# A change to a kernel

A Trainium2 kernel in Tile. Each change is traced through the code before it is run; then its result is given, and at the end why.

## The inputs

The reference program's inputs, by name, type and shape:

~~~text
L0_attn_x: float32 [4, 1024, 256]
L0_attn_wq: float32 [256, 256]
L0_attn_bq: float32 [256]
L0_attn_wk: float32 [256, 256]
L0_attn_bk: float32 [256]
L0_attn_wv: float32 [256, 256]
L0_attn_bv: float32 [256]
L0_attn_wo: float32 [256, 256]
L0_attn_bo: float32 [256]
L0_ffn_wqkv: float32 [2, 256, 1536]
L0_ffn_q_scale: float32 [2, 64]
L0_ffn_k_scale: float32 [2, 64]
L0_ffn_wo: float32 [2, 512, 256]
L0_ffn_ln_g: float32 [2, 256]
L0_ffn_ln_b: float32 [2, 256]
L0_ffn_w1: float32 [2, 256, 1364]
L0_ffn_b1: float32 [2, 1364]
L0_ffn_w2: float32 [2, 682, 256]
L0_ffn_b2: float32 [2, 256]
~~~

## The kernel

This version passes the check below. Parts that the changes do not touch are left out, as marked.

~~~python
from contextlib import ExitStack
import numpy as np
import concourse.bass as bass
import concourse.tile as tile
from concourse import mybir
from concourse._compat import with_exitstack
from concourse.masks import make_identity
F32 = mybir.dt.float32
AF = mybir.ActivationFunctionType
ALU = mybir.AluOpType
AX = mybir.AxisListType
PSUM = bass.MemoryType.PSUM
P = 128
B, T, D = 4, 1024, 256
NW = T // P
NT = B * NW
EPS = 1e-5
NEG = -1.0e30
H, HD, STRIP = 16, 16, 32
NC4 = H // 4
ONE = HD
VW = HD + 1
ASCALE = 0.25
DEPTH, LH, LD = 2, 8, 64
INNER = LH * LD
HID = 682
NF = 6
REST = HID - (NF - 1) * P
N1 = 2 * NF - 1
HALF = D // 2
GRP = 4
SEGQ, SEGK, NSEG = 2 * LH, 2 * LH + 4, 2 * LH + 8
FAST = (4, 2)
NCOL = 4 + DEPTH * (4 + N1)
@with_exitstack
def kernel_body(
# ... lines 37 to 45 left out
    rope: bass.AP,
    scales: bass.AP,
    wqkv: bass.AP,
    wlo: bass.AP,
    w1: bass.AP,
    w2: bass.AP,
    out: bass.AP,
):
    nc = tc.nc
    const = ctx.enter_context(tc.tile_pool(name="const", bufs=1))
    y_sb = const.tile([P, NT, D], F32, name="y_sb")
    keep = ctx.enter_context(tc.tile_pool(name="keep", bufs=1, space=bass.MemoryType.DRAM))
    x_keep = keep.tile([B, P, NW, D], F32, name="x_keep")
    la = ctx.enter_context(tc.tile_pool(name="la", bufs=1))
    actx = ExitStack()
    xpool = actx.enter_context(tc.tile_pool(name="xpool", bufs=2))
    xs = {}
    def load_x(b, t0, t1):
        if t0 == 0:
            xs[b] = xpool.tile([P, NW, D], F32, tag="x", name=f"x_{b}")
        nc.sync.dma_start(
            xs[b][:, t0:t1, :], x[b, t0 * P : t1 * P, :].rearrange("(t p) d -> p t d", p=P),
        )
    load_x(0, 0, NW // 2)
    load_x(0, NW // 2, NW)
    layer = {}
    def load_attn(l):
        wqkv_sb = la.tile([P, 2, 3 * INNER], F32, tag="wqkv", name=f"wqkv_{l}")
        nc.sync.dma_start(wqkv_sb, wqkv[l].rearrange("(c p) n -> p c n", p=P))
        layer.setdefault(l, {}).update(wqkv=wqkv_sb)
    def load_tab(l, i):
        if i == 0:
            sc_sb = la.tile([P, 1, 4 * LD], F32, tag="sc", name=f"sc_{l}")
            nc.sync.dma_start(sc_sb, scales[l : l + 1].partition_broadcast(P))
            layer.setdefault(l, {}).update(sc=sc_sb)
        tab = la.tile([P, GRP, 4 * LD], F32, tag=f"tab{i}", name=f"tab{i}_{l}")
        rows = rope[i * GRP * P : (i + 1) * GRP * P, :]
        nc.sync.dma_start(tab, rows.rearrange("(w p) n -> p w n", p=P))
        layer[l]["flat", i] = tab
        layer[l]["tab", i] = tab.rearrange("p w (a s d) -> p w a s d", a=2, s=2)
    def scale_tab(l, i):
        tab = layer[l]["flat", i]
        nc.gpsimd.tensor_tensor(
            tab, tab, layer[l]["sc"].to_broadcast([P, GRP, 4 * LD]), ALU.mult
        )
    def load_out(l):
        wlo_sb = la.tile([P, NC4, D], F32, tag="wlo", name=f"wlo_{l}")
        nc.sync.dma_start(wlo_sb, wlo[l].rearrange("(c p) n -> p c n", p=P))
        layer[l].update(wlo=wlo_sb)
    cols_sb = const.tile([P, NCOL], F32, name="cols_sb")
    rows_sb = const.tile([P, DEPTH, D], F32, name="rows_sb")
    ident = const.tile([P, P], F32, name="ident")
    make_identity(nc, ident)
    mhalf = const.tile([P, 16], F32, name="mhalf")
    nc.gpsimd.memset(mhalf, -0.5)
    zero = const.tile([P, 1], F32, name="zero")
    nc.gpsimd.memset(zero, 0.0)
    def masked(m, pattern, mult):
        nc.gpsimd.memset(m, 0.0)
        nc.gpsimd.affine_select(
            out=m, in_=m, compare_op=ALU.is_ge, fill=NEG, base=0, pattern=[[pattern, P]],
            channel_multiplier=mult,
        )
    mask_w = const.tile([P, 3 * P], F32, name="mask_w")
# ... lines 110 to 112 left out
    def rstd(pool, var, n, name):
        ve = pool.tile([P, NW], F32, tag="ve", name=f"ve_{name}")
        nc.vector.tensor_scalar_add(ve[:, 0:n], var, EPS)
        rs = pool.tile([P, NW], F32, tag="rs", name=f"rs_{name}")
        nc.gpsimd.tensor_tensor(rs[:, 0:n], ve[:, 0:n], mhalf[:, 0:n], ALU.pow)
        return rs
    with actx:
        aw = actx.enter_context(tc.tile_pool(name="aw", bufs=1))
        a1 = actx.enter_context(tc.tile_pool(name="a1", bufs=1))
        a2 = actx.enter_context(tc.tile_pool(name="a2", bufs=2))
        a3 = actx.enter_context(tc.tile_pool(name="a3", bufs=3))
        a5 = actx.enter_context(tc.tile_pool(name="a5", bufs=5))
        a8 = actx.enter_context(tc.tile_pool(name="a8", bufs=6))
        pat = actx.enter_context(tc.tile_pool(name="pat", bufs=3, space=PSUM))
        pas = actx.enter_context(tc.tile_pool(name="pas", bufs=3, space=PSUM))
        pa1 = actx.enter_context(tc.tile_pool(name="pa1", bufs=2, space=PSUM))
        def one(name):
            return pa1.tile([P, 512], F32, tag="one", name=name)
        mask_c = aw.tile([P, 512], F32, name="mask_c")
        nc.gpsimd.memset(mask_c, 0.0)
        masked(mask_c[:, 384:512], -1, 1)
        wq_sb = aw.tile([P, 2, D], F32, name="wq_sb")
        wk_sb = aw.tile([P, 2, D], F32, name="wk_sb")
        wv_sb = aw.tile([P, 2, D], F32, name="wv_sb")
        wo_sb = aw.tile([P, 2, D], F32, name="wo_sb")
        nc.sync.dma_start(wq_sb, wq.rearrange("(c p) n -> p c n", p=P))
        nc.sync.dma_start(wk_sb, wk.rearrange("(c p) n -> p c n", p=P))
        nc.sync.dma_start(cols_sb, cols)
        nc.sync.dma_start(wv_sb, wv.rearrange("(c p) n -> p c n", p=P))
        rows_c = aw.tile([P, 2, D], F32, name="rows_c")
        nc.sync.dma_start(rows_c, rows[0:2].partition_broadcast(P))
        nc.sync.dma_start(rows_sb, rows[2:].partition_broadcast(P))
        nc.sync.dma_start(wo_sb, wo.rearrange("(c p) n -> p c n", p=P))
        v_sb = []
        for i in range(2):
            v_sb.append(aw.tile([P, NW, H * VW + HD], F32, name=f"v_sb{i}"))
        qbuf = [aw.tile([P, T], F32, name=f"qbuf{i}") for i in range(3)]
        kbuf = [aw.tile([P, T], F32, name=f"kbuf{i}") for i in range(4)]
        nmax = []
        for i in range(NW):
            m = aw.tile([P, 4, STRIP], F32, name=f"nmax{i}")
            nmax.append(m)
        def clear():
            nc.gpsimd.memset(qbuf[1], 0.0)
            nc.gpsimd.memset(kbuf[1], 1.0)
            for v in v_sb:
                nc.gpsimd.memset(v[:, :, H * VW :], 0.0)
                nc.gpsimd.memset(
                    v[:, :, 0 : H * VW].rearrange("p k (h s) -> p k h s", s=VW)[
                        :, :, :, ONE : ONE + 1
                    ],
                    1.0,
                )
            nc.gpsimd.memset(qbuf[2], 0.0)
            for i in (2, 3):
                nc.gpsimd.memset(kbuf[i], 1.0)
        NCH = B * NC4
        UNITS_T = [(0, kt) for kt in range(4)] + [(1, kt) for kt in range(8)]
        UNITS_M = (
# ... lines 172 to 174 left out
        NU = 12
        WARM = 26
        LAG = 2
        stats, xnTs, qTms, dense, avs_, mxs = {}, {}, {}, {}, {}, {}
        qTs, kTs = (lambda n: qbuf[n % 3]), (lambda n: kbuf[n % 4])
        def norm(b, t0=0, t1=NW):
            if t0 == 0:
                xnTs[b] = a1.tile([P, 2, T], F32, tag="xnT", name=f"xnT_{b}")
            mv = a5.tile([P, NW, 2], F32, tag="mv", name=f"mv_{b}_{t0}")
            for t in range(t0, t1):
                st = a2.tile([P, 6], F32, tag="st", name=f"st_{b}_{t}")
                nc.vector.bn_stats(st, xs[b][:, t, :])
                nc.vector.bn_aggr(mv[:, t, :], st)
            rs = rstd(a5, mv[:, t0:t1, 1], t1 - t0, f"a{b}_{t0}")
            for t in range(t0, t1):
                stats[b, "t", t] = (mv[:, t, 0:1], rs[:, t - t0 : t - t0 + 1])
        def prep_x(b, t2):
            for t in (2 * t2, 2 * t2 + 1):
                xn = a3.tile([P, D], F32, tag="xn", name=f"xn_{b}_{t}")
                mean, rs = stats.pop((b, "t", t))
                nc.vector.tensor_scalar(xn, xs[b][:, t, :], mean, rs, ALU.subtract, ALU.mult)
                stats[b, "xn", t] = xn
        def prep_a(b, t2):
            pt = one(f"pxn_{b}_{t2}")
            for i in range(2):
                xn = stats.pop((b, "xn", 2 * t2 + i))
                for c in range(2):
                    o = c * 256 + i * P
                    nc.tensor.transpose(pt[:, o : o + P], xn[:, c * P : (c + 1) * P], ident)
            nc.scalar.copy(
                xnTs[b][:, :, t2 * 256 : (t2 + 1) * 256], pt.rearrange("p (c n) -> p c n", c=2)
            )
        def prep_b(b, t2):
            pv = one(f"pv_{b}_{t2}")
            for i in range(2):
                t = 2 * t2 + i
                for c in range(2):
                    nc.tensor.matmul(
                        pv[:, i * D : (i + 1) * D], lhsT=xnTs[b][:, c, t * P : (t + 1) * P],
                        rhs=wv_sb[:, c, :], start=(c == 0), stop=(c == 1),
                    )
            for i in range(2):
                nc.vector.tensor_tensor(
                    v_sb[b % 2][:, 2 * t2 + i, 0 : H * VW].rearrange("p (h s) -> p h s", s=VW)[
                        :, :, 0:HD
                    ],
                    pv[:, i * D : (i + 1) * D].rearrange("p (h d) -> p h d", h=H),
                    rows_c[:, 0, :].rearrange("p (h d) -> p h d", h=H),
                    ALU.add,
                )
            xb = xs[b][:, 2 * t2 : 2 * t2 + 2, :]
            nc.gpsimd.tensor_tensor(
                xb, xb, rows_c[:, 1:2, :].to_broadcast([P, 2, D]), ALU.add
            )
        def project(b, d, which, h):
            if h == 0:
                dense[b, d, which] = a1.tile(
                    [P, T], F32, tag=f"dense{which}", name=f"dense{which}_{b}_{d}"
                )
            dst, wt = dense[b, d, which], (wq_sb, wk_sb)[which]
            pp = one(f"pp_{b}_{d}_{which}_{h}")
            ts = slice(h * 256, (h + 1) * 256)
            for k in range(2):
                nc.tensor.matmul(
                    pp[:, 0:256], lhsT=wt[:, k, d * P : (d + 1) * P], rhs=xnTs[b][:, k, ts],
                    start=(k == 0), stop=(k == 1),
                )
            nc.scalar.activation(
                dst[:, ts], pp[:, 0:256], AF.Identity,
                bias=cols_sb[:, which * 2 + d : which * 2 + d + 1],
            )
        def spread(n, h, kq=nc.sync):
            b, c = divmod(n, NC4)
            ts = slice(h * 512, (h + 1) * 512)
            for which, dst in enumerate((qTs(n), kTs(n))):
                for j in range(4):
                    r = (c % 2) * 64 + j * HD
                    (kq if which else nc.sync).dma_start(
                        dst[STRIP * j : STRIP * j + HD, ts],
                        dense[b, c // 2, which][r : r + HD, ts],
                    )
        def pair(n, u, pr):
# ... lines 257 to 259 left out
            th = () if first else range(4) if final else (2 * pr, 2 * pr + 1)
            sh = () if final else range(4) if first else (2 - 2 * pr, 3 - 2 * pr)
            def bank(pool, h):
                p, tag = ((pat, "t"), (pas, "s"))[pool]
                return p.tile([P, 512], F32, tag=tag, name=f"{'ts'[pool]}_{n}_{u}_{h}")
            todo = []
            if th:
                qb, kt = UNITS_T[u]
                c0 = max(0, kt * P - qb * 512)
                ts = {h: bank(final and h % 2, h) for h in th}
                for j, h in enumerate(th):
                    r = slice(32 * h, 32 * h + 32)
                    todo.append((j, 0, ts[h][:, c0:512], kTs(n)[r, kt * P : (kt + 1) * P],
                                 qTms[n][r, qb * 512 + c0 : (qb + 1) * 512]))
            if sh:
# ... lines 275 to 277 left out
                w = k1 - k0
                diag = k1 == (i + 1) * P and piece == i // 4
                ss = {h: bank(not (first and h % 2), h) for h in sh}
                for j, h in enumerate(sh):
                    r = slice(32 * h, 32 * h + 32)
                    todo.append((j, 1, ss[h][:, 0:w], qTs(n + 1)[r, i * P : (i + 1) * P],
                                 kTs(n + 1)[r, k0:k1]))
            for j, _, o, lhsT, rhs in sorted(todo, key=lambda x: x[:2]):
                nc.tensor.matmul(o, lhsT=lhsT, rhs=rhs, start=True, stop=True)
            if sh:
                if i >= 4 and piece == 0 and pr == 0:
                    mxs[n + 1, i] = a5.tile([P, 4, 2], F32, tag="mx", name=f"mx_{n + 1}_{i}")
                for h in sh:
                    if i >= 4:
                        acc = mxs[n + 1, i][:, h, piece : piece + 1]
                    else:
                        acc = nmax[i][:, h, ONE : ONE + 1]
                    if diag:
                        junk = a2.tile([P, 512], F32, tag="junk", name=f"junk_{n}_{u}_{h}")
                        nc.vector.tensor_tensor_reduce(
                            out=junk[:, 0:w], in0=ss[h][:, 0:w], in1=mask_c[:, 512 - w : 512],
                            scale=1.0, scalar=-3.0e38, op0=ALU.add, op1=ALU.max, accum_out=acc,
                        )
                    else:
                        nc.vector.tensor_reduce(acc, ss[h][:, 0:w], AX.X, ALU.max)
                if piece and (pr or first):
                    nc.vector.tensor_reduce(
                        nmax[i][:, :, ONE], mxs.pop((n + 1, i)), AX.X, ALU.max
                    )
            for h in th:
                if h % 2 == 0:
                    et = a8.tile([P, 2, 512], F32, tag="et", name=f"et_{n}_{u}_{h}")
                nc.scalar.activation(et[:, h % 2, c0:512], ts[h][:, c0:512], AF.Exp, scale=ASCALE)
                if h % 2 == 0:
                    continue
                if kt >= 4 * qb:
                    d = et[:, :, c0 : c0 + P]
                    nc.gpsimd.affine_select(
                        out=d, in_=d, compare_op=ALU.is_ge, fill=0.0, base=0,
                        pattern=[[0, 2], [1, P]], channel_multiplier=-1,
                    )
                if h == 1:
                    avs_[n, u] = ([], c0)
                avs_[n, u][0].append(et)
        def put_maxima(n, qb):
            if qb == 0:
                qTms[n] = a2.tile([P, T], F32, tag="qTm", name=f"qTm_{n}")
            pm = one(f"pm_{n}_{qb}")
            for i in range(4):
                nc.tensor.transpose(
                    pm[:, i * P : (i + 1) * P],
                    nmax[4 * qb + i].rearrange("p j s -> p (j s)"), ident,
                )
            qs = slice(qb * 512, (qb + 1) * 512)
            nc.vector.tensor_tensor(qTms[n][:, qs], qTs(n)[:, qs], pm, ALU.subtract)
        def products(n, u):
            qb, kt = UNITS_T[u]
            b, c = divmod(n, NC4)
            if kt == 0:
                avs_[n, "acc"] = one(f"av_{n}_{qb}")
            av = avs_[n, "acc"]
            ets, c0 = avs_.pop((n, u))
            for j in range(4):
                nc.tensor.matmul(
                    av[32 * j : 32 * j + 32, c0:512],
                    lhsT=v_sb[b % 2][:, kt, VW * (4 * c + j) : VW * (4 * c + j) + STRIP],
                    rhs=ets[j // 2][:, j % 2, c0:512],
                    start=(kt == 0), stop=(kt == 4 * qb + 3),
                )
            if kt == 4 * qb + 3:
                avs = a2.tile([P, 512], F32, tag="avs", name=f"avs_{n}_{qb}")
                nc.scalar.copy(avs, av)
                avs_[n, "out", qb] = avs
        def put_out(n, qb):
            b, c = divmod(n, NC4)
            avs = avs_.pop((n, "out", qb))
            po = one(f"po_{n}_{qb}")
            for i in range(4):
                nc.tensor.transpose(po[:, i * P : (i + 1) * P], avs[:, i * P : (i + 1) * P], ident)
            po4 = po.rearrange("p (t j s) -> p t j s", t=4, j=4)
            rec = a2.tile([P, 4, 4, 1], F32, tag="rec", name=f"rec_{n}_{qb}")
            nc.vector.reciprocal(rec, po4[:, :, :, ONE : ONE + 1])
            t0 = b * NW + 4 * qb
            nc.vector.tensor_tensor(
                y_sb[:, t0 : t0 + 4, c * 64 : (c + 1) * 64].rearrange(
                    "p t (j d) -> p t j d", j=4
                ),
                po4[:, :, :, 0:HD], rec.to_broadcast([P, 4, 4, HD]), ALU.mult,
            )
        oTs = {}
        def out_a(b, t2):
            pt = one(f"pot_{b}_{t2}")
            for i in range(2):
                for c in range(2):
                    o = (2 * i + c) * P
                    nc.tensor.transpose(
                        pt[:, o : o + P], y_sb[:, b * NW + 2 * t2 + i, c * P : (c + 1) * P], ident
                    )
            oTs[b, t2] = a2.tile([P, 2, 2, P], F32, tag="oT", name=f"oT_{b}_{t2}")
            nc.scalar.copy(oTs[b, t2].rearrange("p i c n -> p (i c n)"), pt)
        def out_b(b, t2):
            pr = one(f"pr_{b}_{t2}")
            oT = oTs.pop((b, t2))
            for i in range(2):
                for c in range(2):
                    nc.tensor.matmul(
                        pr[:, i * D : (i + 1) * D], lhsT=oT[:, i, c, :], rhs=wo_sb[:, c, :],
                        start=(c == 0), stop=(c == 1),
                    )
            t0 = 2 * t2
            xt = xs[b][:, t0 : t0 + 2, :]
            nc.vector.tensor_tensor(xt, pr.rearrange("p (i d) -> p i d", i=2), xt, ALU.add)
            mv = a2.tile([P, 2, 2], F32, tag="mvo", name=f"mvo_{b}_{t2}")
            for i in range(2):
                st = a2.tile([P, 6], F32, tag="sto", name=f"sto_{b}_{t2}_{i}")
                nc.vector.bn_stats(st, xs[b][:, t0 + i, :])
                nc.vector.bn_aggr(mv[:, i, :], st)
            rs = rstd(a2, mv[:, :, 1], 2, f"o{b}_{t2}")
            stats[b, t2] = (mv, rs)
        def out_c(b, t2):
            mv, rs = stats.pop((b, t2))
            for i in range(2):
                t = 2 * t2 + i
                nc.vector.tensor_scalar(
                    y_sb[:, b * NW + t, :], xs[b][:, t, :], mv[:, i, 0:1], rs[:, i : i + 1],
                    ALU.subtract, ALU.mult,
                )
            if t2 == 3:
                nc.sync.dma_start(x_keep[b], xs.pop(b))
                if b + 2 < B:
                    load_x(b + 2, 0, NW)
        def fillers(n):
            b, c = divmod(n, NC4)
            f = [[] for _ in range(NU)]
            def put(u, fn, *a):
                f[u].append((fn, a))
            def spreads(u, h):
                put(u, spread, n + 2, h)
                put(u, spread, n + 3, h)
            def outs(ob, t2, u):
                put(u, out_a, ob, t2)
                put(u + 1, out_b, ob, t2)
                if u + 2 < NU:
                    put(u + 2, out_c, ob, t2)
            def quarters(pb, d, first, *slots):
                for i, u in enumerate(slots):
                    put(u, project, pb, d, (first + i) % 2, (first + i) // 2)
            put(1, put_maxima, n, 1)
            if n >= 1:
                put(2, put_out, n - 1, 1)
            more = b + 1 < B
            if c == 0:
                if b == 0:
                    put(0, prep_b, 0, 2)
                    put(3, prep_b, 0, 3)
                    quarters(0, 1, 1, 2, 4, 5, 6, 7, 8, 9)
                    spreads(6, 0)
                else:
                    put(0, out_c, b - 1, 1)
                    quarters(b, 1, 4, 0, 7, 8, 9)
                    spreads(3, 0)
                    outs(b - 1, 2, 3)
                    outs(b - 1, 3, 5)
                spreads(9, 1)
            if c == 1 and more:
                for t2, u in enumerate((3, 5, 7, 9)):
                    put((0, 3, 5, 7)[t2], norm, b + 1, 2 * t2, 2 * t2 + 2)
                    put(u - 1, prep_x, b + 1, t2)
                    put(u, prep_a, b + 1, t2)
                    put(u + 1, prep_b, b + 1, t2)
            if c == 2 and more:
                quarters(b + 1, 0, 0, 0, 3, 4, 5, 6, 7, 8, 9)
                spreads(5, 0)
                spreads(9, 1)
            if c == 3:
                if more:
                    quarters(b + 1, 1, 0, 0, 3, 4, 5)
                put(6, put_out, n, 0)
                if n + 1 < NCH:
                    put(7, put_maxima, n + 1, 0)
                outs(b, 0, 8)
                outs(b, 1, 10)
            else:
                if c != 1:
                    put(10, put_maxima, n + 1, 0)
                put(11, put_out, n, 0)
            return f
        with tc.manual_schedule(
            engines={
# ... lines 467 to 469 left out
        ):
            warm = one("warm")
            for _ in range(WARM):
                nc.tensor.matmul(warm[:, 0:P], lhsT=ident, rhs=ident, start=True, stop=True)
            nc.gpsimd.memset(qbuf[0], 0.0)
            nc.gpsimd.memset(kbuf[0], 1.0)
            norm(0, 0, NW // 2)
            for m in nmax:
                nc.gpsimd.memset(m, 0.0)
            for t2 in range(2):
                prep_x(0, t2)
                prep_a(0, t2)
            for i in range(4):
                project(0, 0, i % 2, i // 2)
            spread(0, 0, nc.scalar)
            norm(0, NW // 2, NW)
            for t2 in range(2, 4):
                prep_x(0, t2)
                prep_a(0, t2)
            clear()
            for i in range(2):
                project(0, 0, i, 2)
            for n in range(-1, NCH):
                if n >= 0:
                    f = fillers(n)
                else:
                    f = [[] for _ in range(NU)]
                    f[0] = [(project, (0, 0, i, 3)) for i in range(2)]
                    f[0] += [(spread, (0, 1, nc.scalar)), (spread, (1, 0)), (spread, (1, 1))]
                    f[3] = [(load_x, (1, 0, NW))]
                    f[5] = [(put_maxima, (0, 0))]
                    f[7] = [(prep_b, (0, 0))]
                    f[9] = [(prep_b, (0, 1))]
                    f[11] = [(project, (0, 1, 0, 0))]
                if n == 1:
# ... lines 505 to 511 left out
                for u in range(NU):
                    pair(n, u, 0)
                    m, w = (n, u - LAG) if u >= LAG else (n - 1, u - LAG + NU)
                    if m >= 0:
                        products(m, w)
                    if n % NC4 == 1 and u == 8:
                        put_maxima(n + 1, 0)
                    pair(n, u, 1)
                    for fn, a in f[u]:
                        fn(*a)
            for w in range(LAG, 0, -1):
                products(NCH - 1, NU - w)
            out_c(B - 1, 1)
            put_out(NCH - 1, 1)
            for fn in (out_a, out_b, out_c):
                for t2 in (2, 3):
                    fn(B - 1, t2)
    lw = ctx.enter_context(tc.tile_pool(name="lw", bufs=1))
    f1 = ctx.enter_context(tc.tile_pool(name="f1", bufs=1))
    f2 = ctx.enter_context(tc.tile_pool(name="f2", bufs=2))
    f3 = ctx.enter_context(tc.tile_pool(name="f3", bufs=3))
    f4 = ctx.enter_context(tc.tile_pool(name="f4", bufs=4))
    f5 = ctx.enter_context(tc.tile_pool(name="f5", bufs=5))
    ps = ctx.enter_context(tc.tile_pool(name="ps", bufs=8, space=PSUM))
    def one(name):
        return ps.tile([P, 512], F32, tag="one", name=name)
    NG = NW // GRP
# ... lines 539 to 543 left out
    N = len(wins)
    state, ffn = {}, {}
    ring_sb = f1.tile([P, 3 * NSEG * P + 2 * 4 * P], F32, name="ring_sb")
    ring = ring_sb[:, 0 : 3 * NSEG * P].rearrange("p (s k n) -> p s k n", s=3, k=NSEG)
    edges = ring_sb[:, 3 * NSEG * P :].rearrange("p (b k n) -> p b k n", b=2, k=4)
    turned = f1.tile([P, NSEG, 4, 32], F32, name="turned")
    nc.gpsimd.memset(turned, 0.0)
    def fast(n):
        return n < FAST[0] or n >= N - FAST[1]
    def load_ffn(l):
        w1_sb = lw.tile([P, 2, N1 * P], F32, tag="w1", name=f"w1_{l}")
        nc.sync.dma_start(w1_sb, w1[l].rearrange("(c p) n -> p c n", p=P))
        c0 = 4 + l * (4 + N1)
        layer[l].update(
            w1=w1_sb, lg=cols_sb[:, c0 : c0 + 2], lb=cols_sb[:, c0 + 2 : c0 + 4],
            b1=cols_sb[:, c0 + 4 : c0 + 4 + N1],
        )
    def load_ffn2(l):
        w2_sb = lw.tile([P, NF, D], F32, tag="w2", name=f"w2_{l}")
        nc.sync.dma_start(w2_sb, w2[l].rearrange("(c p) n -> p c n", p=P))
        layer[l].update(w2=w2_sb)
    def ytile(n):
        _, b, _, w = wins[n]
        return b * NW + w
    def transposed(n):
        G, b, l, w = wins[n]
        t = ytile(n)
        pt = one(f"py_{n}")
        for c in range(2):
            nc.tensor.transpose(pt[:, c * P : (c + 1) * P], y_sb[:, t, c * P : (c + 1) * P], ident)
        hT = f2.tile([P, 2, P + 1], F32, tag="hT", name=f"hT_{n}")
# ... lines 575 to 579 left out
        edge = f4.tile([P, 1], F32, tag="edge", name=f"edge_{n}")
# ... lines 581 to 583 left out
    def qkv(n):
# ... lines 585 to 587 left out
        wt, tab5 = layer[l]["wqkv"], layer[l]["tab", w // GRP]
# ... lines 589 to 595 left out
        m2 = f1.tile([P, 2, INNER], F32, tag="m2", name=f"m2_{n}")
        rot = f2.tile([P, 2, INNER], F32, tag="rot", name=f"rot_{n}")
        m3 = f1.tile([P, 2, INNER], F32, tag="m3", name=f"m3_{n}")
# ... lines 599 to 612 left out
        last = w % GRP == GRP - 1
        vt = (f3 if last else f5).tile(
# ... lines 615 to 618 left out
    def rotate(n):
        rot = state[n, "rot"]
        m2, m3 = state.pop((n, "m"))
        ss = f2.tile([P, 2 * LH], F32, tag="ss", name=f"ss_{n}")
# ... lines 623 to 626 left out
        rn = f2.tile([P, 2 * LH, 1], F32, tag="rn", name=f"rn_{n}")
# ... lines 628 to 631 left out
    def before(n):
        G, b, l, w = wins[n]
        if w % GRP == 0:
            return edges[:, b % 2], True
        return ring[:, n % 3, SEGK:NSEG], n % 3 == 2
    def settle(n):
        G, b, l, w = wins[n]
        own = state.pop((n, "vt"))
        if w == 0:
            state[n, "blocks"] = [(1, own)]
        else:
            behind = before(n)[1]
            state[n, "blocks"] = [(1 - behind, own), (int(behind), state[b, "kv"])]
        state[b, "kv"] = own
# ... lines 646 to 676 left out
    def turn(n):
        rot = state.pop((n, "rot"))
        for a, k in ((0, SEGQ), (1, SEGK)):
            pt = one(f"pt{a}_{n}")
            for i in range(4):
                nc.tensor.transpose(
                    pt[:, i * P : (i + 1) * P], rot[:, a, i * P : (i + 1) * P], ident
                )
            copy = nc.vector.tensor_copy if a else nc.scalar.copy
            copy(ring[:, (n + 1) % 3, k : k + 4], pt.rearrange("p (c n) -> p c n", c=4))
        settle(n)
    def keep_edge(n):
        G, b, l, w = wins[n]
        if w % GRP == GRP - 1 and w + 1 < NW:
            nc.scalar.copy(edges[:, b % 2], ring[:, (n + 1) % 3, SEGK:NSEG])
    def scores(n, g):
# ... lines 693 to 695 left out
        lo, m0 = (P if w == 0 else 0), (P if w and behind else 0)
        if g == 0:
            for k in ("nmx", "sum", "rsum"):
                state[n, k] = f2.tile([P, LH], F32, tag=f"l{k}", name=f"l{k}_{n}")
# ... lines 700 to 716 left out
        e = f4.tile([P, 4, 2 * P], F32, tag="e", name=f"e_{n}_{g}")
# ... lines 718 to 733 left out
    def scale_e(n, g):
        lo = P if wins[n][3] == 0 else 0
        sums, rsum, e = state[n, "sum"], state[n, "rsum"], state[n, "e", g]
        hs = slice(4 * g, 4 * g + 4)
        nc.vector.reciprocal(rsum[:, hs], sums[:, hs])
        for i in range(4):
            h = 4 * g + i
            nc.gpsimd.tensor_scalar(
                e[:, i, lo:], e[:, i, lo:], rsum[:, h : h + 1], 1.0, ALU.mult, ALU.mult
            )
    def turn_e(n, c):
        lo = P if wins[n][3] == 0 else 0
# ... lines 746 to 753 left out
        dst = ring[:, n % 3, 4 * c : 4 * c + 4].rearrange("p (a b) n -> p a (b n)", a=2)[:, :, lo:]
        copy = nc.scalar.copy if c % 2 else nc.vector.tensor_copy
        copy(dst, pe.rearrange("p (a n) -> p a n", a=2)[:, :, lo:])
    def weigh(n, c):
# ... lines 758 to 760 left out
        po, eT = state[n, "po"], ring[:, n % 3]
# ... lines 762 to 769 left out
        if c == 3:
            oT = f2.tile([P, 4, P], F32, tag="loT", name=f"loT_{n}")
            nc.scalar.copy(oT.rearrange("p c n -> p (c n)"), po)
            state[n, "oT"] = oT
    def attend(n):
        G, b, l, w = wins[n]
        oT, wt = state.pop((n, "oT")), layer[l]["wlo"]
# ... lines 777 to 788 left out
        t0 = t - GRP + 1
        if w < GRP:
            hs = f4.tile([P, GRP, HALF], F32, tag="hs", name=f"hs_{G}")
# ... lines 792 to 798 left out
        if w + 1 < NW:
            nxt = f4.tile([P, GRP, HALF], F32, tag="hs", name=f"hsn_{G}")
            nc.sync.dma_start(nxt[0:1, 0, :], y_sb[P - 1 : P, t, HALF:D])
            ffn[l, b, "hs"] = nxt
        if l == DEPTH - 1:
            xr = f1.tile([P, GRP, D], F32, tag="xr", name=f"xr_{G}")
            nc.sync.dma_start(xr, x_keep[b, :, t0 - b * NW : t0 - b * NW + GRP, :])
            ffn[G, "xr"] = xr
    def f_norm(G):
        l, b, g = groups[G]
        t0 = b * NW + GRP * g
        hs = ffn[G, "hs"]
        mv = f2.tile([P, GRP, 2], F32, tag="fmv", name=f"fmv_{G}")
        for i in range(GRP):
            st = f3.tile([P, 2, 6], F32, tag="fst", name=f"fst_{G}_{i}")
            nc.vector.bn_stats(st[:, 0, :], y_sb[:, t0 + i, 0:HALF])
            nc.vector.bn_stats(st[:, 1, :], hs[:, i, :])
            nc.vector.bn_aggr(mv[:, i, :], st.rearrange("p a n -> p (a n)"))
        ffn[G, "mv"] = (mv, rstd(f2, mv[:, :, 1], GRP, f"f{G}"))
    def f_hn(G):
        l, b, g = groups[G]
        t0 = b * NW + GRP * g
        hs = ffn.pop((G, "hs"))
        mv, rs = ffn.pop((G, "mv"))
        for i in range(GRP):
            hn = f4.tile([P, D], F32, tag="hn", name=f"hn_{G}_{i}")
# ... lines 825 to 836 left out
    def f_turn(G):
# ... lines 838 to 845 left out
        hnT = f1.tile([P, 2, GRP * P], F32, tag="hnT", name=f"hnT_{G}")
# ... lines 847 to 852 left out
        act = f1.tile([P, NF, GRP * P], F32, tag="act", name=f"act_{G}")
        nc.gpsimd.memset(act[64:P, NF - 1, :], 0.0)
        ffn[G, "act"] = act
    def f_up(G, f):
        l, b, g = groups[G]
        hnT, act, wt, b1 = ffn[G, "hnT"], ffn[G, "act"], layer[l]["w1"], layer[l]["b1"]
# ... lines 859 to 867 left out
        ge = f2.tile([P, GRP * P], F32, tag="ge", name=f"ge_{G}_{f}")
# ... lines 869 to 882 left out
        act, wt = ffn[G, "act"], layer[l]["w2"]
        t0 = b * NW + GRP * g
# ... lines 885 to 898 left out
    F_PLAN = {
# ... lines 900 to 903 left out
    F_END = max(F_PLAN)
    def f_start(G):
        sooner = 6 if G == 0 else 3 if G == len(groups) - 1 else 0
        return 3 * (GRP * G + GRP + 3) + 2 - sooner
    def feed(n, place):
        for G in range(len(groups)):
            i = 3 * n + place - f_start(G)
            for fn, *a in F_PLAN.get(i, []):
                fn(G, *a)
            if G == len(groups) // DEPTH - 1:
                if i == 14:
                    load_ffn(1)
                if i == 17:
                    load_ffn2(1)
# ... lines 918 to 927 left out
        def at(n, late, soon):
            return [w for w in range(N) if w + (soon if fast(w) else late) == n]
# ... lines 930 to 982 left out
def kernel(**inputs):
# ... lines 984 to 987 left out
    def hidden(w):
        w = w.reshape(*w.shape[:-1], 2, HID)
        full = w[..., : HID - REST]
        rest = np.concatenate([w[..., HID - REST :], np.zeros((*w.shape[:-1], P // 2 - REST), f)], -1)
        flat = lambda v: v.reshape(*v.shape[:-2], -1)
        return np.concatenate([flat(full), flat(rest)], -1)
    def columns(v):
        return v.reshape(-1, P).T
# ... lines 996 to 998 left out
    qs, ks = g["ffn_q_scale"], g["ffn_k_scale"]
# ... lines 1000 to 1018 left out
    args = [
        nc.dram_tensor(k, a.shape, mybir.dt.from_np(a.dtype), kind="ExternalInput").ap()
        for k, a in arrays.items()
    ]
    args.append(nc.dram_tensor("out_0_dram", (B, T, D), F32, kind="ExternalOutput").ap())
# ... lines 1024 to 1028 left out
~~~

## The check

Each version is built for the chip and then run in the instruction-level simulator with its race detector on. The run must end, and the outputs must be finite and agree with the reference within bounds. A version can fail by a data race, a semaphore race, a deadlock, NaN or inf, wrong values, a read of memory that it has not written, or a refusal by the build. The simulator fills memory that was never written with NaN and refuses most reads of bytes that still belong to an earlier tile. Tile gives a tile its slot at its first write; tiles of one tag take their slots in the order in which the code first writes them, while other ready work may be reordered; a deadlock over slots is found when the kernel is built.

## Change 1, to the kernel above

~~~diff
--- before.py
+++ after.py
@@ -56,6 +56,7 @@
     y_sb = const.tile([P, NT, D], F32, name="y_sb")
     keep = ctx.enter_context(tc.tile_pool(name="keep", bufs=1, space=bass.MemoryType.DRAM))
     x_keep = keep.tile([B, P, NW, D], F32, name="x_keep")
+    keep4 = ctx.enter_context(tc.tile_pool(name="keep4", bufs=4, space=bass.MemoryType.DRAM))
     la = ctx.enter_context(tc.tile_pool(name="la", bufs=1))
     actx = ExitStack()
     xpool = actx.enter_context(tc.tile_pool(name="xpool", bufs=2))
@@ -146,15 +147,14 @@
         v_sb = []
         for i in range(2):
             v_sb.append(aw.tile([P, NW, H * VW + HD], F32, name=f"v_sb{i}"))
-        qbuf = [aw.tile([P, T], F32, name=f"qbuf{i}") for i in range(3)]
+        qbuf = [aw.tile([P, T], F32, name=f"qbuf{i}") for i in range(4)]
         kbuf = [aw.tile([P, T], F32, name=f"kbuf{i}") for i in range(4)]
-        nmax = []
-        for i in range(NW):
-            m = aw.tile([P, 4, STRIP], F32, name=f"nmax{i}")
-            nmax.append(m)
+        nmax = aw.tile([P, 2, STRIP], F32, name="nmax")
+        xturn = aw.tile([P, GRP, 2, 4, 32], F32, name="xturn")
+        oT = aw.tile([P, 2, T], F32, name="oT")
         def clear():
             nc.gpsimd.memset(qbuf[1], 0.0)
-            nc.gpsimd.memset(kbuf[1], 1.0)
+            nc.gpsimd.memset(kbuf[1], -1.0)
             for v in v_sb:
                 nc.gpsimd.memset(v[:, :, H * VW :], 0.0)
                 nc.gpsimd.memset(
@@ -163,9 +163,9 @@
                     ],
                     1.0,
                 )
-            nc.gpsimd.memset(qbuf[2], 0.0)
             for i in (2, 3):
-                nc.gpsimd.memset(kbuf[i], 1.0)
+                nc.gpsimd.memset(qbuf[i], 0.0)
+                nc.gpsimd.memset(kbuf[i], -1.0)
         NCH = B * NC4
         UNITS_T = [(0, kt) for kt in range(4)] + [(1, kt) for kt in range(8)]
         UNITS_M = (
@@ -175,11 +175,17 @@
         NU = 12
         WARM = 26
         LAG = 2
-        stats, xnTs, qTms, dense, avs_, mxs = {}, {}, {}, {}, {}, {}
-        qTs, kTs = (lambda n: qbuf[n % 3]), (lambda n: kbuf[n % 4])
+        stats, xnTs, dense, avs_, mxs = {}, {}, {}, {}, {}
+        qTs, kTs = (lambda n: qbuf[n % 4]), (lambda n: kbuf[n % 4])
+        def strips(o, lhsT, rhs, k):
+            for r in range(0, P, STRIP):
+                nc.tensor.matmul(
+                    o[r : r + STRIP], lhsT=lhsT[:, r : r + STRIP], rhs=rhs,
+                    start=(k == 0), stop=(k == 1), skip_group_check=True,
+                )
         def norm(b, t0=0, t1=NW):
             if t0 == 0:
-                xnTs[b] = a1.tile([P, 2, T], F32, tag="xnT", name=f"xnT_{b}")
+                xnTs[b] = a1.tile([P, NW, 2, P], F32, tag="xnT", name=f"xnT_{b}")
             mv = a5.tile([P, NW, 2], F32, tag="mv", name=f"mv_{b}_{t0}")
             for t in range(t0, t1):
                 st = a2.tile([P, 6], F32, tag="st", name=f"st_{b}_{t}")
@@ -199,19 +205,34 @@
             for i in range(2):
                 xn = stats.pop((b, "xn", 2 * t2 + i))
                 for c in range(2):
-                    o = c * 256 + i * P
+                    o = (2 * i + c) * P
                     nc.tensor.transpose(pt[:, o : o + P], xn[:, c * P : (c + 1) * P], ident)
             nc.scalar.copy(
-                xnTs[b][:, :, t2 * 256 : (t2 + 1) * 256], pt.rearrange("p (c n) -> p c n", c=2)
-            )
+                xnTs[b][:, 2 * t2 : 2 * t2 + 2].rearrange("p t c n -> p (t c n)"), pt
+            )
+        def turn_x(b, g, i):
+            for t in (2 * i, 2 * i + 1):
+                nc.vector.transpose(
+                    xturn[:, t].rearrange("p c j r -> p (c j r)"), stats.pop((b, "xn", GRP * g + t))
+                )
+            if i == 0:
+                return
+            dst = xnTs[b][:, GRP * g : GRP * g + GRP].rearrange("p t c n -> p (t c) n")
+            src = xturn.rearrange("p t c j r -> p (t c) j r")
+            for d in range(4):
+                for a in range(4):
+                    j = (a + d) % 4
+                    nc.sync.dma_start(
+                        dst[32 * j : 32 * j + 32, :, 32 * a : 32 * a + 32],
+                        src[32 * a : 32 * a + 32, :, j, :],
+                    )
         def prep_b(b, t2):
             pv = one(f"pv_{b}_{t2}")
             for i in range(2):
                 t = 2 * t2 + i
                 for c in range(2):
-                    nc.tensor.matmul(
-                        pv[:, i * D : (i + 1) * D], lhsT=xnTs[b][:, c, t * P : (t + 1) * P],
-                        rhs=wv_sb[:, c, :], start=(c == 0), stop=(c == 1),
+                    strips(
+                        pv[:, i * D : (i + 1) * D], xnTs[b][:, t, c, :], wv_sb[:, c, :], c
                     )
             for i in range(2):
                 nc.vector.tensor_tensor(
@@ -235,9 +256,9 @@
             pp = one(f"pp_{b}_{d}_{which}_{h}")
             ts = slice(h * 256, (h + 1) * 256)
             for k in range(2):
-                nc.tensor.matmul(
-                    pp[:, 0:256], lhsT=wt[:, k, d * P : (d + 1) * P], rhs=xnTs[b][:, k, ts],
-                    start=(k == 0), stop=(k == 1),
+                strips(
+                    pp[:, 0:256], wt[:, k, d * P : (d + 1) * P],
+                    xnTs[b][:, 2 * h : 2 * h + 2, k, :], k,
                 )
             nc.scalar.activation(
                 dst[:, ts], pp[:, 0:256], AF.Identity,
@@ -270,7 +291,7 @@
                 for j, h in enumerate(th):
                     r = slice(32 * h, 32 * h + 32)
                     todo.append((j, 0, ts[h][:, c0:512], kTs(n)[r, kt * P : (kt + 1) * P],
-                                 qTms[n][r, qb * 512 + c0 : (qb + 1) * 512]))
+                                 qTs(n)[r, qb * 512 + c0 : (qb + 1) * 512]))
             if sh:
                 i, piece = UNITS_M[u]
                 k0 = piece * 512
@@ -279,7 +300,7 @@
                 diag = k1 == (i + 1) * P and piece == i // 4
                 ss = {h: bank(not (first and h % 2), h) for h in sh}
                 for j, h in enumerate(sh):
-                    r = slice(32 * h, 32 * h + 32)
+                    r = slice(32 * h, 32 * h + HD)
                     todo.append((j, 1, ss[h][:, 0:w], qTs(n + 1)[r, i * P : (i + 1) * P],
                                  kTs(n + 1)[r, k0:k1]))
             for j, _, o, lhsT, rhs in sorted(todo, key=lambda x: x[:2]):
@@ -291,7 +312,7 @@
                     if i >= 4:
                         acc = mxs[n + 1, i][:, h, piece : piece + 1]
                     else:
-                        acc = nmax[i][:, h, ONE : ONE + 1]
+                        acc = nmax[:, 0, 4 * h + i : 4 * h + i + 1]
                     if diag:
                         junk = a2.tile([P, 512], F32, tag="junk", name=f"junk_{n}_{u}_{h}")
                         nc.vector.tensor_tensor_reduce(
@@ -302,7 +323,7 @@
                         nc.vector.tensor_reduce(acc, ss[h][:, 0:w], AX.X, ALU.max)
                 if piece and (pr or first):
                     nc.vector.tensor_reduce(
-                        nmax[i][:, :, ONE], mxs.pop((n + 1, i)), AX.X, ALU.max
+                        nmax[:, 1, i - 4 : 16 : 4], mxs.pop((n + 1, i)), AX.X, ALU.max
                     )
             for h in th:
                 if h % 2 == 0:
@@ -320,71 +341,68 @@
                     avs_[n, u] = ([], c0)
                 avs_[n, u][0].append(et)
         def put_maxima(n, qb):
-            if qb == 0:
-                qTms[n] = a2.tile([P, T], F32, tag="qTm", name=f"qTm_{n}")
-            pm = one(f"pm_{n}_{qb}")
-            for i in range(4):
-                nc.tensor.transpose(
-                    pm[:, i * P : (i + 1) * P],
-                    nmax[4 * qb + i].rearrange("p j s -> p (j s)"), ident,
-                )
-            qs = slice(qb * 512, (qb + 1) * 512)
-            nc.vector.tensor_tensor(qTms[n][:, qs], qTs(n)[:, qs], pm, ALU.subtract)
-        def products(n, u):
+            mt = a2.tile([P, STRIP], F32, tag="mt", name=f"mt_{n}_{qb}")
+            nc.vector.transpose(mt, nmax[:, qb, :])
+            way = keep4.tile([4 * GRP, P], F32, tag="way", name=f"way_{n}_{qb}")
+            for a in range(4):
+                nc.sync.dma_start(
+                    way[:, 32 * a : 32 * a + 32], mt[32 * a : 32 * a + 4 * GRP, :]
+                )
+            nc.sync.dma_start(
+                qTs(n)[ONE:P:STRIP, qb * 512 : (qb + 1) * 512],
+                way.rearrange("(j i) x -> j (i x)", j=4),
+            )
+        def products(n, u, part=None):
             qb, kt = UNITS_T[u]
             b, c = divmod(n, NC4)
             if kt == 0:
                 avs_[n, "acc"] = one(f"av_{n}_{qb}")
             av = avs_[n, "acc"]
-            ets, c0 = avs_.pop((n, u))
+            ets, c0 = avs_[n, u]
+            mid = (c0 + 512) // 2
+            lo, hi = ((c0, 512), (c0, mid), (mid, 512))[0 if part is None else 1 + part]
             for j in range(4):
                 nc.tensor.matmul(
-                    av[32 * j : 32 * j + 32, c0:512],
+                    av[32 * j : 32 * j + 32, lo:hi],
                     lhsT=v_sb[b % 2][:, kt, VW * (4 * c + j) : VW * (4 * c + j) + STRIP],
-                    rhs=ets[j // 2][:, j % 2, c0:512],
-                    start=(kt == 0), stop=(kt == 4 * qb + 3),
-                )
+                    rhs=ets[j // 2][:, j % 2, lo:hi],
+                    start=(kt == 0), stop=(kt == 4 * qb + 3), skip_group_check=True,
+                )
+            if part == 0:
+                return
+            del avs_[n, u]
             if kt == 4 * qb + 3:
                 avs = a2.tile([P, 512], F32, tag="avs", name=f"avs_{n}_{qb}")
                 nc.scalar.copy(avs, av)
                 avs_[n, "out", qb] = avs
         def put_out(n, qb):
+            t1 = a2.tile([P, 16, 32], F32, tag="t1", name=f"t1_{n}_{qb}")
+            nc.vector.transpose(t1.rearrange("p q s -> p (q s)"), avs_.pop((n, "out", qb)))
+            rec = a2.tile([P, 16, 1], F32, tag="rec", name=f"rec_{n}_{qb}")
+            nc.vector.reciprocal(rec, t1[:, :, ONE : ONE + 1])
+            nc.gpsimd.tensor_tensor(
+                t1[:, :, 0:HD], t1[:, :, 0:HD], rec.to_broadcast([P, 16, HD]), ALU.mult
+            )
+            avs_[n, "t1", qb] = t1
+        def put_oT(n, qb):
             b, c = divmod(n, NC4)
-            avs = avs_.pop((n, "out", qb))
-            po = one(f"po_{n}_{qb}")
-            for i in range(4):
-                nc.tensor.transpose(po[:, i * P : (i + 1) * P], avs[:, i * P : (i + 1) * P], ident)
-            po4 = po.rearrange("p (t j s) -> p t j s", t=4, j=4)
-            rec = a2.tile([P, 4, 4, 1], F32, tag="rec", name=f"rec_{n}_{qb}")
-            nc.vector.reciprocal(rec, po4[:, :, :, ONE : ONE + 1])
-            t0 = b * NW + 4 * qb
-            nc.vector.tensor_tensor(
-                y_sb[:, t0 : t0 + 4, c * 64 : (c + 1) * 64].rearrange(
-                    "p t (j d) -> p t j d", j=4
-                ),
-                po4[:, :, :, 0:HD], rec.to_broadcast([P, 4, 4, HD]), ALU.mult,
-            )
-        oTs = {}
-        def out_a(b, t2):
-            pt = one(f"pot_{b}_{t2}")
+            t3 = a2.tile([P, 512], F32, tag="t3", name=f"t3_{n}_{qb}")
+            nc.vector.transpose(t3, avs_.pop((n, "t1", qb)).rearrange("p q s -> p (q s)"))
+            for j in range(4):
+                r = (c % 2) * 64 + j * HD
+                nc.sync.dma_start(
+                    oT[r : r + HD, c // 2, qb * 512 : (qb + 1) * 512],
+                    t3[STRIP * j : STRIP * j + HD, :],
+                )
+        def out_b(b, t2):
+            pr = one(f"pr_{b}_{t2}")
+            t0 = 2 * t2
             for i in range(2):
                 for c in range(2):
-                    o = (2 * i + c) * P
-                    nc.tensor.transpose(
-                        pt[:, o : o + P], y_sb[:, b * NW + 2 * t2 + i, c * P : (c + 1) * P], ident
+                    strips(
+                        pr[:, i * D : (i + 1) * D], oT[:, c, (t0 + i) * P : (t0 + i + 1) * P],
+                        wo_sb[:, c, :], c,
                     )
-            oTs[b, t2] = a2.tile([P, 2, 2, P], F32, tag="oT", name=f"oT_{b}_{t2}")
-            nc.scalar.copy(oTs[b, t2].rearrange("p i c n -> p (i c n)"), pt)
-        def out_b(b, t2):
-            pr = one(f"pr_{b}_{t2}")
-            oT = oTs.pop((b, t2))
-            for i in range(2):
-                for c in range(2):
-                    nc.tensor.matmul(
-                        pr[:, i * D : (i + 1) * D], lhsT=oT[:, i, c, :], rhs=wo_sb[:, c, :],
-                        start=(c == 0), stop=(c == 1),
-                    )
-            t0 = 2 * t2
             xt = xs[b][:, t0 : t0 + 2, :]
             nc.vector.tensor_tensor(xt, pr.rearrange("p (i d) -> p i d", i=2), xt, ALU.add)
             mv = a2.tile([P, 2, 2], F32, tag="mvo", name=f"mvo_{b}_{t2}")
@@ -415,17 +433,21 @@
                 put(u, spread, n + 2, h)
                 put(u, spread, n + 3, h)
             def outs(ob, t2, u):
-                put(u, out_a, ob, t2)
-                put(u + 1, out_b, ob, t2)
+                put(u, out_b, ob, t2)
                 if u + 2 < NU:
                     put(u + 2, out_c, ob, t2)
             def quarters(pb, d, first, *slots):
                 for i, u in enumerate(slots):
                     put(u, project, pb, d, (first + i) % 2, (first + i) // 2)
-            put(1, put_maxima, n, 1)
             if n >= 1:
                 put(2, put_out, n - 1, 1)
+                put(3, put_oT, n - 1, 1)
             more = b + 1 < B
+            if n + 1 < NCH:
+                put(4, put_maxima, n + 1, 0)
+                put(11, put_maxima, n + 1, 1)
+            put(6, put_out, n, 0)
+            put(7, put_oT, n, 0)
             if c == 0:
                 if b == 0:
                     put(0, prep_b, 0, 2)
@@ -434,33 +456,29 @@
                     spreads(6, 0)
                 else:
                     put(0, out_c, b - 1, 1)
-                    quarters(b, 1, 4, 0, 7, 8, 9)
-                    spreads(3, 0)
-                    outs(b - 1, 2, 3)
-                    outs(b - 1, 3, 5)
+                    quarters(b, 1, 4, 0, 2, 4, 5)
+                    spreads(1, 0)
+                    outs(b - 1, 2, 6)
+                    outs(b - 1, 3, 8)
                 spreads(9, 1)
             if c == 1 and more:
-                for t2, u in enumerate((3, 5, 7, 9)):
-                    put((0, 3, 5, 7)[t2], norm, b + 1, 2 * t2, 2 * t2 + 2)
-                    put(u - 1, prep_x, b + 1, t2)
-                    put(u, prep_a, b + 1, t2)
-                    put(u + 1, prep_b, b + 1, t2)
+                for t2, u in enumerate((1, 3, 5, 7)):
+                    put(u - 1, norm, b + 1, 2 * t2, 2 * t2 + 2)
+                    put(u + 1, prep_x, b + 1, t2)
+                    put(u + 2, turn_x, b + 1, t2 // 2, t2 % 2)
+                put(10, prep_b, b + 1, 0)
+                put(11, prep_b, b + 1, 1)
             if c == 2 and more:
-                quarters(b + 1, 0, 0, 0, 3, 4, 5, 6, 7, 8, 9)
+                quarters(b + 1, 0, 0, 0, 1, 2, 4, 6, 7, 8, 9)
                 spreads(5, 0)
                 spreads(9, 1)
+                put(3, prep_b, b + 1, 2)
+                put(11, prep_b, b + 1, 3)
             if c == 3:
                 if more:
-                    quarters(b + 1, 1, 0, 0, 3, 4, 5)
-                put(6, put_out, n, 0)
-                if n + 1 < NCH:
-                    put(7, put_maxima, n + 1, 0)
-                outs(b, 0, 8)
-                outs(b, 1, 10)
-            else:
-                if c != 1:
-                    put(10, put_maxima, n + 1, 0)
-                put(11, put_out, n, 0)
+                    quarters(b + 1, 1, 0, 0, 2, 4, 6)
+                outs(b, 0, 9)
+                outs(b, 1, 11)
             return f
         with tc.manual_schedule(
             engines={
@@ -472,10 +490,9 @@
             for _ in range(WARM):
                 nc.tensor.matmul(warm[:, 0:P], lhsT=ident, rhs=ident, start=True, stop=True)
             nc.gpsimd.memset(qbuf[0], 0.0)
-            nc.gpsimd.memset(kbuf[0], 1.0)
+            nc.gpsimd.memset(kbuf[0], -1.0)
             norm(0, 0, NW // 2)
-            for m in nmax:
-                nc.gpsimd.memset(m, 0.0)
+            nc.gpsimd.memset(nmax, 0.0)
             for t2 in range(2):
                 prep_x(0, t2)
                 prep_a(0, t2)
@@ -489,6 +506,7 @@
             clear()
             for i in range(2):
                 project(0, 0, i, 2)
+            on_pe = (project, prep_b, out_b)
             for n in range(-1, NCH):
                 if n >= 0:
                     f = fillers(n)
@@ -497,10 +515,10 @@
                     f[0] = [(project, (0, 0, i, 3)) for i in range(2)]
                     f[0] += [(spread, (0, 1, nc.scalar)), (spread, (1, 0)), (spread, (1, 1))]
                     f[3] = [(load_x, (1, 0, NW))]
-                    f[5] = [(put_maxima, (0, 0))]
+                    f[4] = [(put_maxima, (0, 0))]
                     f[7] = [(prep_b, (0, 0))]
                     f[9] = [(prep_b, (0, 1))]
-                    f[11] = [(project, (0, 1, 0, 0))]
+                    f[11] = [(project, (0, 1, 0, 0)), (put_maxima, (0, 1))]
                 if n == 1:
                     load_attn(0)
                     load_tab(0, 0)
@@ -512,18 +530,20 @@
                 for u in range(NU):
                     pair(n, u, 0)
                     m, w = (n, u - LAG) if u >= LAG else (n - 1, u - LAG + NU)
+                    apart = 0 <= n < NCH - 1 and not any(fn in on_pe for fn, _ in f[u])
                     if m >= 0:
-                        products(m, w)
-                    if n % NC4 == 1 and u == 8:
-                        put_maxima(n + 1, 0)
+                        products(m, w, 0 if apart else None)
                     pair(n, u, 1)
+                    if m >= 0 and apart:
+                        products(m, w, 1)
                     for fn, a in f[u]:
                         fn(*a)
             for w in range(LAG, 0, -1):
                 products(NCH - 1, NU - w)
             out_c(B - 1, 1)
             put_out(NCH - 1, 1)
-            for fn in (out_a, out_b, out_c):
+            put_oT(NCH - 1, 1)
+            for fn in (out_b, out_c):
                 for t2 in (2, 3):
                     fn(B - 1, t2)
     lw = ctx.enter_context(tc.tile_pool(name="lw", bufs=1))
~~~

### Trace

1. Hunks in order.
   - `keep4`: DRAM pool with `bufs=4`, used by `way` [16, 128].
   - `qbuf` goes from 3 to 4 tiles. `nmax` becomes one [P, 2, 32] tile. `xturn` and `oT` are new. The `kbuf` filler is -1.0.
   - `qTs` uses `n % 4`, `qTms` goes, and `strips` issues four 32-column matmuls per product.
   - `xnT` becomes [P, NW, 2, P]; `prep_a` follows it. `turn_x` is new, and `prep_b` and `project` use `strips`.
   - `pair`: scores read `qTs(n)`, the maxima matmuls use 16 rows, and the accumulators go to `nmax` columns.
   - `put_maxima` goes through a Vector transpose, DRAM and a strided DMA.
   - `products` gains `part`, a column split of bank `av`, with `skip_group_check=True`.
   - `put_out`, `put_oT` and `out_b` replace the PE transposes; `out_a` goes.
   - `fillers` is rescheduled, and the main loop gains `apart`.

2. Maxima in q. Who writes row 16 of each strip before the scores read it? `kbuf` rows 16..31 hold -1, and `qbuf` rows 16..31 hold 0 from the memsets. `put_maxima` writes `qTs(n)[ONE:P:STRIP, ...]`, which is partitions 16, 48, 80 and 112. Scores then give q·k - max. The maxima matmuls read `32 * h : 32 * h + HD`, so a stale maximum is outside their 16 rows. `clear()` covers `qbuf[1..3]`, and the prologue covers `qbuf[0]`.

3. Layout of the maxima. For i<4 the column is 4h+i. For i>=4, `i - 4 : 16 : 4` names four columns; i=7 gives 3, 7, 11, 15. The transpose works in 32×32 blocks, as the Trainium skill's Vector page states, so mt[32a+s, x] = nmax[32a+x, s]. Then way[s, 32a+x] holds it, and `(j i) x -> j (i x)` puts head j, query i*128+x in place. Columns 16..31 are zero from the memset. The order of `UNITS_M` is left out. A maximum taken early would only shift all scores of a query equally, so no value fault follows from that line.

4. Four `qbuf` slots. During n=4, `spread` fills buffers of n+2=6 (slot 2) and n+3=7 (slot 3). Slot 3 last served n=3, whose score matmuls were issued before n=4. Slots 0 and 1 are n=4 and n+1=5. No live buffer is reused.

5. `turn_x`. xturn[32a+s, t, c, j, x] = xn[32a+x, 128c+32j+s]. The DMA moves `src[32a.., :, j, :]` to `dst[32j.., :, 32a..]`, giving channel 32j+s and token 32a+x: the transpose wanted. Sixteen (a, j) pairs cover the half. With t2=0, `prep_x` is at u=2 and `turn_x` at u=3; the next `prep_x` is at u=4, so at most two `xn` live against three slots.

6. Projection order. At c=2 the slots 0,1,2,4 fill columns 0..511 of dense d=0, then `spreads(5, 0)`; slots 6..9 fill the rest, and `spreads(9, 1)` is put after them. At c=3 slots 0,2,4,6 fill the lower half of d=1; the next c=0 spreads it at u=1, and slots 0,2,4,5 fill the upper half before u=9. Written before read.

7. `strips`. Could four starts disturb each other? Each writes `o[r : r + STRIP]`, a separate quadrant. The Trainium skill's PSUM page says a first matmul clears the whole 2 KiB bank on the quadrants it writes. In `prep_b`, i=0 runs c=0 and c=1 to completion before i=1 starts in the same bank, and its cleared bits are not needed again: data stay. That closes it, and `out_b` has the same nesting.

8. `put_out` and `put_oT`. t1[32j+x, q, s] = avs[32j+s, 32q+x], so column ONE is the denominator per query and the multiply is per query. The second transpose restores channel rows, and 16 rows per strip go to `oT`. `put_oT(n-1, 1)` at u=3 precedes `out_b` t2=2 at u=6 and t2=3 at u=8. The new batch's `put_oT(n, 0)` at u=7 touches columns 0..511 only, which those two do not read.

9. `products` split. With `part` 0 then 1, both carry `start=(kt == 0)` into the same bank and quadrants. Is kt=0 ever split? kt=0 is w=0 and w=4, which run at u=2 and u=6 (LAG 2). `apart` requires no `project`, `prep_b` or `out_b` in `f[u]`.
   - c=0, b=0: quarters occupy 2 and 6. c=0, b>0: `project` at 2, `out_b` at 6. Not split.
   - c=2 with more: slots include 2 and 6. c=3 with more: 2 and 6. Not split.
   - c=1, n=1: f[2] is `put_out`, `norm`, `prep_x`; f[6] is `put_out`, `norm`, `prep_x`. None is in `on_pe`, so `apart` is True.

10. Run n=1, u=2 by hand. UNITS_T[0] is (0, 0): c0=0, mid=256. Part 0 writes columns 0..255 with start True: bits cleared over the bank quadrant, then set on 0..255. After `pair(1, 2, 1)`, part 1 writes 256..511 with start True: it clears the bits of the whole bank quadrant again, including 0..255, and sets only 256..511. At u=3, kt=1 has c0=128 and start False. Columns 128..255 find clear bits and are overwritten, so key tile 0 is lost there; columns 256..511 add properly. Columns 0..127 keep their data, since no later key tile writes them.

11. At u=6, qb=1, kt=0 is split at 256 as well. kt=1 covers 0..511 with start False, and overwrites columns 0..255: queries 512..767 lose keys 0..127. The numerator rows and the ONE row lose the same terms, so the result is a finite softmax over a smaller key set. Does anything restore it? No later matmul revisits key tile 0, and `skip_group_check=True` asks the simulator not to check the groups. The same occurs at n=5, 9, 13 and, with no `on_pe` filler, n=14.

12. Remaining places. The SBUF total cannot be formed from the printed lines; net growth of the attention part is about 8.5 KiB. The 3-D `rhs` in `project` has 256 elements per partition against `pp[:, 0:256]`. The strided q DMA steps partitions in dim 0 only. These leave small build risks, not findings.

13. Weighing: the second start in one open bank quadrant is fixed by program order on the PE queue, hence certain on every schedule. It drops 128 keys for 128 queries in the first half and 256 in the second, in four heads per batch (eight in the last). The forecast is finite wrong values.

Verdict before the run: it gives wrong values (chance of passing: 6 in 100).

### Result

The version read memory that it had not written, or went out of bounds.

~~~text
RuntimeError: Attempt to read data for psum tensor av_1_0_1370 (id: 197) accessed memory that's potentially conflicting with
  - av_0_1_933 (line 131, id: 123)
~~~

## Trying a fix

A read through the PSUM tile av_1_0_1370 meets bytes that still belong to av_1_0_933, a second tile of the same name. At n=1, u=2, `apart` is true and w=0, so `products(m, w, 0)` and `products(m, w, 1)` both enter `if kt == 0:` and both call `one(f"av_{n}_{qb}")`. The second tile receives columns 256..511 only; kt=1 starts at column 128, so columns 0..127 are never written through it, yet the final copy reads the whole tile. The split call under `apart` sets this off. Steps 9 and 10 found the repeated start, but took both parts for one tile. A repair needs one tile and one start per group. Keeping kt=0 whole supplies both at once, in both halves and every chunk; guarding only the allocation would leave the second start.

~~~diff
--- before.py
+++ after.py
@@ -531,5 +531,8 @@
                     pair(n, u, 0)
                     m, w = (n, u - LAG) if u >= LAG else (n - 1, u - LAG + NU)
-                    apart = 0 <= n < NCH - 1 and not any(fn in on_pe for fn, _ in f[u])
+                    apart = (
+                        0 <= n < NCH - 1 and UNITS_T[w][1] > 0
+                        and not any(fn in on_pe for fn, _ in f[u])
+                    )
                     if m >= 0:
                         products(m, w, 0 if apart else None)
~~~

Every kt=0 product now runs whole: one `one()` call, one start per quadrant, and all 512 columns written. Later key tiles may still split, with start False on disjoint columns of the same tile. The `et` count stays within six: four from the two previous units and two from the current one. No space is added. What remains is a fault hidden later, in the batch change through `turn_x`, the `oT` reuse or left-out lines; the printed order of these holds, so a pass is likely. Chance of passing: 80 in 100.

The patched version passed the check.

The pass confirms that the split at kt=0 was the fault. The patch, which was not run on a chip, cures it: each group has one tile and one start. It gives up the split at u=2 and u=6 of n=1, 5, 9, 13 and 14. `if kt == 0 and part != 1:` together with `start=(kt == 0 and part != 1)` would keep that split; no run tested that.

## Why change 1 failed

The deciding rule is the check's: most reads of bytes still belonging to an earlier tile are refused. Before the change, `products` ran once per unit, so kt=0 took one tile. A chip would be harmed (not run): by the Trainium skill's PSUM page, part 1's start clears the bits of its bank, so that kt=1 overwrites key tile 0 in columns 128..255 for qb=0 and 0..255 for qb=1. If the second tile lies in another bank, the copy for qb=0 also takes stale bytes in columns 0..127.

The trace in hindsight. Step 10 chose the right call, n=1, u=2, but went wrong in assuming one accumulator tile for both parts: "Columns 0..127 keep their data" is true of the bytes if the two tiles share a slot, but they belong to the first tile, and the copy reads through the second. Step 9's "into the same bank" holds if the two tiles share a slot, as the message suggests, but it passes over the second tile too. Counting `one()` calls per (n, qb) would have shown two tiles, and the c0 values 128, 256, 384 would have shown which columns the second lacks. Step 11 has the same slip for qb=1, though there key tile 1 covers all 512 columns.

Step 13's forecast of "finite wrong values", and the verdict with it, is false: the simulator refuses the read, so the run gives no outputs to compare.

The list n=1, 5, 9, 13, 14 in step 11 recounts correctly.

To carry over. When a function is split into calls by a part argument, check each allocation and each accumulation start in it for running once per part. Then check that every column finally read was written under the allocation through which it is read.
